# A change to a kernel

A Trainium2 kernel in raw Bass for eight cores. Each change is traced through the code before it is run; then its result is given, and at the end why.

## The inputs

From the reference program:

~~~python
kernel_name = 'mk_metaformer_d2_conv_nchw128_8f74b1'
~~~

The reference program's inputs, by name, type and shape, before any split over the cores:

~~~text
x: float32 [16, 128, 28, 28]
L0_conv_W: float32 [128, 128, 3, 3]
L0_ffn_sigma: float32 [16]
L0_ffn_phi: float32 [4096, 16]
L0_ffn_M_u: float32 [4, 3, 128, 128]
L0_ffn_M_phi_plus: float32 [4, 16, 128, 128]
L0_ffn_M_phi_minus: float32 [4, 16, 128, 128]
L0_ffn_log_weights: float32 [4]
L0_ffn_gumbel: float32 [4]
L1_conv_weights: float32 [128, 128, 3, 3]
L1_conv_bias: float32 [128]
L1_ffn_gate_w: float32 [64, 128]
L1_ffn_gate_b: float32 [64]
L1_ffn_weight1: float32 [64, 129, 512]
L1_ffn_weight2: float32 [64, 513, 128]
~~~

## The kernel

This version passes the check below. Parts that the changes do not touch are left out, as marked.

~~~python
from contextlib import ExitStack
import concourse.bass as bass
from concourse import mybir
F32 = mybir.dt.float32
BF16 = mybir.dt.bfloat16
ALU = mybir.AluOpType
ACT = mybir.ActivationFunctionType
AX_X = mybir.AxisListType.X
CORES = 8
IMAGES = 16
B, C, H, W = IMAGES // CORES, 128, 28, 28
T = H * W
HALF = T // 2
ROWS = H // 2
HP, WP = H + 2, W + 2
TAPS = 9
# ... lines 17 to 23 stand in the diff
PER_GROUP = C // GROUPS
SLOT_SETS = 4
N_OPT, K_F, N_LAG = 4, 16, 3
FRACS = (1, 2, 4, 8)
REACHES = (3, 0, T // 8), (2, T // 8, T // 4), (1, T // 4, T // 2), (0, T // 2, T)
NF = T // 2
PT, PN = 98, T // 2 // 98
SLOTS = 128 // K_F
MAT_PART = (0, 1, 2, 0, 1, 2, 0, 1)
HAT_PART = (0, 0, 0, 1, 1, 1, 2, 2)
MP = C * C // SLOTS
PIECES = 4
PIECE = MP // PIECES
MATRIX_STEPS = 7
QUAD = 4
CHUNK_QUADS = (14,) * 7
CHUNKS = len(CHUNK_QUADS)
ROW_GROUPS = (0, 1, 2), (3, 4), (5,), (6,)
EARLY_STORES = 2
IDFT_LOADS = (0, 1), (2, 3), (4, 5), (6,)
FMAX = QUAD * max(CHUNK_QUADS)
YB = 4
UC = 2 * 3 * B * 2 * QUAD
YR = 2 * B * 2 * QUAD
E, HID, O = 64, 512, 128
HC = HID // 128
TT, NT = 112, T // 112
EG = E // GROUPS
TE = 4
TSTEPS = EG // TE
# ... lines 54 to 56 left out
W1_LOADS = EG // W1_STEP
W1_PARTS = (EG * (TSTEPS - 1) // TSTEPS, EG // TSTEPS)
# ... lines 59 to 67 left out
class Tile:
    def __init__(self, j, tap, merged):
        self.j, self.tap, self.merged = j, tap, merged
        self.dy, self.dx = divmod(tap, 3)
        self.rows = slice(int(self.dy == 0), H - int(self.dy == 2))
        self.cols = slice(int(self.dx == 0), W - int(self.dx == 2))
# ... lines 74 to 83 left out
CUT_AT = {19: 0, 25: 1, 31: 2}
# ... lines 85 to 91 left out
def plan_steps():
    steps = list(zip(*(tiles_of_group(g) for g in range(GROUPS))))
    for first in range(0, STEPS, 2 * PLAN_STEPS):
        act, dve = 0.0, 0.0
        for n in range(first, first + PLAN_STEPS):
# ... lines 97 to 100 left out
            for t in tiles:
                if t.merged is not None:
                    dve += DVE_TILE + DVE_MERGE
            for t in tiles:
                if t.merged is None:
# ... lines 106 to 114 left out
def act_runs():
    on = {(t.j, t.tap, g) for tiles in DISTANCE_STEPS for g, t in enumerate(tiles) if t.on_act and t.j // PLAN_J % 2 == 0}
    runs = []
    for j, tap, g in sorted(on):
        if (j, tap, g - 1) not in on:
# ... lines 120 to 122 left out
            runs.append((slice(j, j + PLAN_J + 1, PLAN_J), tap, slice(g, stop)))
    return runs
class Mem:
    def __init__(self, nc, ctx, tag):
        self.nc, self.ctx, self.tag = nc, ctx, tag
    def sb(self, name, shape, dt=F32, side="left"):
        return self.ctx.enter_context(self.nc.sbuf_tensor(f"{self.tag}_{name}", shape, dt, side=side))
    def banks(self, name, n):
# ... lines 131 to 135 left out
    def sems(self, names):
        return [self.sem(s) for s in names.split()]
class Room:
    def __init__(self, at):
        self.at, self.used = at, 0
    def take(self, n):
        self.used += n
        return self.at[:, self.used - n:self.used]
def cols(h):
    return slice(h * HALF, (h + 1) * HALF)
def strip(i):
    return slice(i * STRIP, (i + 1) * STRIP)
def grid(ap):
    return ap.rearrange("p (h w) -> p h w", w=W)
def frame_inner(xpad):
    def inner(q):
        b, h = divmod(q, 2)
        return xpad[:, b, 1 + ROWS * h:1 + ROWS * (h + 1), 1:W + 1]
    return inner
def quarter(x, first=0):
    def at(q):
        b, h = divmod(q, 2)
        return x[:, b, first + h * HALF:first + (h + 1) * HALF]
    return at
def hold_clock(pe, const, bank, n):
    for _ in range(n):
        pe.matmul(bank[:, 0:C], const["mean"][:], const["mean"][:], start=True, stop=True)
class Norm:
    def __init__(self, nc, ctx, tag, const, eps, stat, source, inner, room=None):
        m = Mem(nc, ctx, tag)
        self.const, self.eps, self.stat, self.source, self.inner = const, eps, stat, source, inner
        if room is None:
            self.sq, self.sd = m.sb("sq", [128, QUARTERS, HALF])[:], m.sb("sd", [128, STRIP])[:]
# ... lines 169 to 176 stand in the diff
                pe.wait_ge(*image_in[q // 2])
            pe.matmul(self.stat[q][:, 0:HALF], self.const["mean"][:], self.source(q), start=True, stop=True).then_inc(self.mean_ok, 1)
    def pe_variances(self, pe):
        for q in range(QUARTERS):
            pe.wait_ge(self.squared, q + 1)
            for i in range(STRIPS):
                mm = pe.matmul(self.stat[0][RG * q:RG * (q + 1), 0:STRIP], self.const["gather"][:, RG - 1 - i:2 * RG - 1 - i],
                               self.sq[:, q, strip(i)], start=(i == 0), stop=(i == STRIPS - 1))
# ... lines 185 to 191 stand in the diff
                mm = pe.matmul(self.stat[q][:, strip(i)], self.const["spread"][rows, i], self.sd[rows], start=True, stop=True)
                if i == STRIPS - 1:
                    mm.then_inc(self.spread, 1)
    def act_squares(self, act):
        for q in range(QUARTERS):
            act.wait_ge(self.centred, q + 1)
            act.activation(grid(self.sq[:, q]), self.inner(q), ACT.Square).then_inc(self.squared, 1)
# ... lines 199 to 205 stand in the diff
            dve.tensor_tensor(self.inner(q), grid(self.source(q)), grid(self.stat[q][:, 0:HALF]), ALU.subtract).then_inc(self.centred, 1)
    def dve_scale(self, dve):
        for q in range(QUARTERS):
# ... lines 209 to 216 stand in the diff
        m = Mem(nc, ctx, "a")
        z = m.sb("z", [128, B, 1 + T + 1])
        w = m.sb("w", [128, PER_GROUP, TAPS, GROUPS])
        neg = m.sb("neg", [128, PER_GROUP, TAPS, GROUPS])
        over = m.sb("over", [128, PER_GROUP, TAPS, GROUPS])
        edges = m.sb("edges", [RG, T])
        sides = m.sb("sides", [RG, 4])
        selectors = m.sb("selectors", [128, PER_GROUP * PER_GROUP])
        signed_all = m.sb("signed_all", [128, 1])
        diff = m.sb("diff", [128, SLOT_SETS, GROUPS, B, T])
        col = m.sb("col", [128, 8])
        even, odd = (Room(mat[:, s].rearrange("p e d -> p (e d)").bitcast(F32)) for s in range(2))
        cand = even.take(N_OPT * 2 * PIECE).rearrange("p (n a c) -> p n a c", n=N_OPT, a=2)
        total = even.take(2 * PIECE).rearrange("p (a c) -> p a c", a=2)
        ab = even.take(2 * PIECE).rearrange("p (a c) -> p a c", a=2)
        mpart = even.take(3 * PIECE).bitcast(BF16).rearrange("p (s a c) -> p s a c", s=3, a=2)
        phi = even.take(2 * PN * RG)[0:PT].rearrange("p (o i r) -> p o i r", o=2, i=PN)
        signed_sum = even.take(C)
        edge_sum = even.take(C)[0:RG]
        row3 = odd.take(B * T).rearrange("p (b t) -> p b t", b=B)
        box = odd.take(B * T).rearrange("p (b t) -> p b t", b=B)
        dft = odd.take(2 * T)[0:PT].rearrange("p (o t) -> p o t", o=2)
        signed = odd.take(PER_GROUP * TAPS * GROUPS).rearrange("p (j t g) -> p j t g", t=TAPS, g=GROUPS)
        norm = Norm(nc, ctx, "an", const, 0, fp, quarter(x), lambda q: grid(quarter(z, 1)(q)), odd.take(QUARTERS * HALF + STRIP))
        ones = odd.take(C)
        logw, gum, soft, same = (odd.take(N_OPT) for _ in range(4))
        strips = dft, norm.sq[0:PT].rearrange("p (a h) t -> p a (h t)", a=2)
        acc = m.banks("acc", QUARTERS)
        w_in, ident_in, small_in, cand_in, const_ok, spread_ok = m.sems(
            "w_in ident_in small_in cand_in const_ok spread_ok")
        x_in = m.sems("x_in0 x_in1")
        step, gate_neg, exp_ok, sig_ok, framed, ones_ok, neg_ok, tables_ok = m.sems(
            "step gate_neg exp_ok sig_ok framed ones_ok neg_ok tables_ok")
        sum_copied, summed, phi_in, signs_ok, constants_ok, constants_taken, act_tile, dve_tile, set_free = m.sems(
            "sum_copied summed phi_in signs_ok constants_ok constants_taken act_tile dve_tile set_free")
        SIGNED, SIGN_SUMS = 1, 2 + GROUPS
        combined, cut, image_added = m.sems("combined cut image_added")
        strip_in = m.sems("strip_in0 strip_in1")
        strip_used, edges_ok = m.sems("strip_used edges_ok")
# ... lines 256 to 258 left out
        def image(t):
            return z[:, :, 1:1 + T].rearrange("p b (h w) -> p b h w", w=W)[
                :, :, t.rows.start + t.dy - 1:t.rows.stop + t.dy - 1, t.cols.start + t.dx - 1:t.cols.stop + t.dx - 1]
        def tile(n, g):
            return diff[:, n % SLOT_SETS, g]
        def placed(n, g, t):
            return tile(n, g).rearrange("p b (h w) -> p b h w", w=W)[:, :, t.rows, t.cols]
        @block.sync
        def _(sp):
            for b in range(B):
                sp.dma_start(x[:, b], dram["x"][:, b]).then_inc(x_in[b], 16)
            for dst, name in ((logw, "log_weights"), (gum, "gumbel"), (sig, "sigma")):
                sp.dma_start(dst[:], dram[name]).then_inc(small_in, 16)
            sp.dma_start(const["ident"][:], dram["ident"]).then_inc(ident_in, 16)
            sp.dma_start(w[:], dram["w0"]).then_inc(w_in, 16)
            def load_strip(i):
                if i >= 2:
                    sp.wait_ge(strip_used, i - 1)
                elif i == 1:
                    sp.wait_ge(norm.var_ok, 1)
                sp.dma_start(strips[i % 2], dram["dft"][:, :, i]).then_inc(strip_in[i % 2], 16)
            sp.dma_start(phi[:], dram["phi"]).then_inc(phi_in, 16)
            for piece in range(PIECES):
                part = slice(piece * PIECE, (piece + 1) * PIECE)
                if piece:
                    sp.wait_ge(combined, MATRIX_STEPS * (piece - 1) + 4)
                sp.dma_start(cand[:], dram["mat"][:, :, :, part]).then_inc(cand_in, 16)
# ... lines 286 to 289 left out
                sp.dma_start(dram["mat_parts"].rearrange("q k s a c -> (q k) s a c")[:, :, :, part], mpart[:])\
# ... lines 291 to 299 left out
        def _(pool):
            pool.memset(z[:, :, 0:1], 0.0).then_inc(framed, 1)
            pool.memset(z[:, :, T + 1:T + 2], 0.0).then_inc(framed, 1)
# ... lines 303 to 312 left out
        def _(act):
            act.wait_ge(gate_neg, 1)
            act.activation(soft[:], soft[:], ACT.Exp, bias=col[:, 1:2]).then_inc(exp_ok, 1)
# ... lines 316 to 320 left out
            act.wait_ge(norm.normed, QUARTERS)
            act.wait_ge(neg_ok, 1)
            for n, tiles in enumerate(DISTANCE_STEPS):
                piece, at = matrix_place(n)
                if at in CUT_AT:
                    part = CUT_AT[at]
                    act.wait_ge(combined, MATRIX_STEPS * piece + 5 + part)
                    if piece and part == 0:
                        act.wait_ge(parts_stored, 16 * piece)
                    act.activation(mpart[:, part], ab[:], ACT.Copy).then_inc(cut, 1)
                if n == SUMS_STEP - 1:
                    act.activation(row3[:], z[:, :, 1:1 + T], ACT.Copy).then_inc(sum_copied, 1)
                if n == SUMS_STEP + 2:
                    act.wait_ge(summed, 2)
                    act.activation(box[:], row3[:], ACT.Copy).then_inc(sum_copied, 1)
                if n >= SLOT_SETS:
                    act.wait_ge(set_free, n - SLOT_SETS + 1)
                for g, t in enumerate(tiles):
                    if t.on_act:
                        act.activation(placed(n, g, t), image(t), ACT.Relu, bias=neg[:, t.j, t.tap, g:g + 1]).then_inc(act_tile, 1)
# ... lines 341 to 345 left out
        def _(dve):
            count = [0]
            def then(ins):
                count[0] += 1
                ins.then_inc(step, 1)
                dve.wait_ge(step, count[0])
            dve.memset(const["mean"][:], 1.0 / C).then_inc(const_ok, 1)
# ... lines 353 to 355 left out
            dve.memset(const["gather"][:, RG - 1:RG], 1.0 / C).then_inc(const_ok, 1)
# ... lines 357 to 359 left out
            dve.tensor_scalar(col[:, 1:2], col[:, 0:1], -1.0, None, ALU.mult).then_inc(gate_neg, 1)
# ... lines 361 to 364 left out
                dve.tensor_copy(const["spread"][rows], const["ident"][rows, RG * q:RG * q + STRIPS, None].to_broadcast([RG, STRIPS, C]))\
                   .then_inc(spread_ok, 1)
            dve.wait_ge(w_in, 16)
            dve.tensor_scalar(neg[:], w[:], -1.0, None, ALU.mult).then_inc(neg_ok, 1)
            norm.dve_invert(dve)
            dve.wait_ge(exp_ok, 1)
# ... lines 371 to 385 left out
            def sum_step(i):
                if i < 2:
                    dve.wait_ge(sum_copied, 1)
                    dst = row3[:].rearrange("p b (h w) -> p b h w", w=W)
# ... lines 390 to 396 left out
                if i % 2:
                    dve.wait_ge(summed, i)
                dve.tensor_tensor(to, to, of, ALU.add).then_inc(summed, 1)
            def edges_step(i):
                table = edges[:].rearrange("r (h w) -> r h w", w=W)
                taps = const["ident"][0:RG, 0:TAPS].rearrange("r (y x) -> r y x", x=3)
                if i == 0:
                    dve.memset(edges[:], 0.0).then_inc(edges_ok, 1)
                    for k, its in enumerate((taps[:, 0, :], taps[:, 2, :], taps[:, :, 0], taps[:, :, 2])):
                        dve.tensor_reduce(sides[:, k:k + 1], its, AX_X, ALU.add).then_inc(edges_ok, 1)
# ... lines 407 to 414 left out
            def signs_step(g):
                if g == 0:
                    dve.wait_ge(tables_ok, 4)
                    dve.tensor_tensor(signed[:], signed[:], w[:], ALU.mult).then_inc(signs_ok, 1)
                    dve.wait_ge(signs_ok, SIGNED)
                    dve.tensor_scalar(over[:], signed[:], 0.0, None, ALU.max).then_inc(signs_ok, 1)
                dve.tensor_reduce(signed_sum[:, g * PER_GROUP:(g + 1) * PER_GROUP], signed[:, :, :, g], AX_X, ALU.add).then_inc(signs_ok, 1)
            def matrix_step(piece, i):
                done = MATRIX_STEPS * piece + i
                if i == 0:
                    dve.wait_ge(cand_in, 16 * (piece + 1))
                if done:
                    dve.wait_ge(combined, done)
# ... lines 428 to 437 left out
                else:
                    part = i - N_OPT - 1
                    dve.wait_ge(cut, 3 * piece + part + 1)
# ... lines 441 to 443 left out
            done = 0
            for n, tiles in enumerate(DISTANCE_STEPS):
                if n >= SLOT_SETS:
                    dve.wait_ge(set_free, n - SLOT_SETS + 1)
                elif n == 0:
                    dve.wait_ge(norm.normed, QUARTERS)
                mine = sorted((t.merged is None, g) for g, t in enumerate(tiles) if not t.on_act)
                made = {}
                for _, g in mine:
# ... lines 453 to 456 left out
                    else:
                        dve.tensor_scalar(tile(n, g), z[:, :, t.dx:t.dx + T], scalar, None, ALU.max).then_inc(dve_tile, 1)
                    done += 1
                    made[g] = done
                for alone, g in mine:
                    if not alone:
# ... lines 463 to 465 left out
                        under = tile(n, g)[:, :, W:T]
# ... lines 467 to 477 left out
                if n == EDGES_STEP + 2:
# ... lines 479 to 481 left out
                    dve.tensor_copy(edge_sum[:].rearrange("p (g j) -> p j g", g=GROUPS),
                                    fp[2][0:RG, 0:C].rearrange("p (j g) -> p j g", g=GROUPS)).then_inc(constants_taken, 1)
# ... lines 484 to 490 left out
        def _(pe):
# ... lines 492 to 495 left out
            pe.wait_ge(spread_ok, QUARTERS)
# ... lines 497 to 499 left out
            for n, tiles in enumerate(DISTANCE_STEPS):
                if n == EDGES_STEP:
                    pe.wait_ge(ones_ok, 1)
                    pe.wait_ge(signs_ok, SIGN_SUMS)
                    pe.matmul(fp[1][:, 0:1], signed_sum[:], ones[:, 0:1], start=True, stop=True, skip_group_check=True).then_inc(constants_ok, 1)
# ... lines 505 to 509 left out
                if n >= EDGES_STEP + 8 and n % 8 == EDGES_STEP % 8 and (n - EDGES_STEP) // 8 - 1 < QUARTERS:
                    q = (n - EDGES_STEP) // 8 - 1
                    b, h = divmod(q, 2)
                    pe.wait_ge(summed, 4)
# ... lines 514 to 542 left out
def chunk_table(tab, n):
    first = sum(CHUNK_QUADS[:n])
    return tab[:, first:first + CHUNK_QUADS[n]]
def spectral_forward(nc, dram, const, gates, reach, hats, tab, tab_out, x, fp):
    PAD = N_LAG - 1
    wts, hard, sig = gates["wts"], gates["hard"], gates["sig"]
    with ExitStack() as ctx:
# ... lines 550 to 552 left out
        kept = m.sb("kept", [128, B, 2, NF])
# ... lines 554 to 558 left out
        turned = m.banks("turned", 2 * B)
        arp = turned
        norm = Norm(nc, ctx, "bn", const, 1, turned, quarter(x), lambda q: grid(quarter(us, PAD)(q)))
        fwd = [turned, fp]
        dft_in, mu_in, hat_taken, hats_cut, hats_left, hats_stored, hats_in, step, muw_ok = m.sems(
            "dft_in mu_in hat_taken hats_cut hats_left hats_stored hats_in step muw_ok")
        turn_ok, turn_taken, ar_ok, fwd_ok, kept_ok, sums_ok, table_ok, padded = m.sems(
# ... lines 566 to 599 left out
        def _(pe):
# ... lines 601 to 604 left out
            for k in range(B):
                pe.wait_ge(norm.normed, QUARTERS)
                for p in range(2):
                    for s in range(2):
                        for c in range(PN // 2):
                            first = PAD + 4 * PT * c + 2 * s + p
                            at = (2 * s + c) * C
                            mm = pe.transpose(turned[2 * k + p][0:PT, at:at + C], us[:, k, first:first + 4 * PT - 3:4], const["ident"][:])
                    mm.then_inc(turn_ok, 1)
            pe.wait_ge(turn_taken, 2 * B)
# ... lines 615 to 633 left out
        def _(act):
            act.wait_ge(hat_taken, 1)
            act.activation(hpart[:, 0], hat[:], ACT.Copy).then_inc(hats_cut, 1)
            norm.act_squares(act)
            for part in range(1, 3):
                act.wait_ge(hats_left, part)
                act.activation(hpart[:, part], hat[:], ACT.Copy).then_inc(hats_cut, 1)
# ... lines 641 to 643 left out
            for n in range(2 * B):
                k, p = divmod(n, 2)
                act.wait_ge(turn_ok, n + 1)
                act.activation(ut[:, k, p].rearrange("t s i c -> t (s i c)"), turned[n][0:PT, :], ACT.Copy).then_inc(turn_taken, 1)
            for k in range(B):
                for p in range(2):
                    act.wait_ge(fwd_ok, 2 * k + p + 1)
                    act.activation(kept[:, k, p], fwd[k][2 * p][:, 0:NF], ACT.Copy).then_inc(kept_ok, 1)
                for p in range(2):
                    act.wait_ge(sums_ok, 2 * k + p + 1)
                    act.activation(columns(k, p, 1, 1), columns(k, p, 0, 0), ACT.Copy)
                    act.activation(columns(k, p, 0, 1), columns(k, p, 1, 0), ACT.Copy, scale=-1.0).then_inc(table_ok, 1)
        @block.vector
        def _(dve):
            count = [0]
            def then(ins):
                count[0] += 1
                ins.then_inc(step, 1)
                dve.wait_ge(step, count[0])
            dve.tensor_scalar(hat[:], fp[0][:, 0:NF], sig[:, 0:1], None, ALU.mult).then_inc(hat_taken, 1)
            norm.dve_centre(dve)
            for part in range(2):
                dve.wait_ge(hats_cut, part + 1)
                dve.tensor_tensor(hat[:], hat[:], hpart[:, part], ALU.subtract).then_inc(hats_left, 1)
# ... lines 668 to 680 left out
            for k in range(B):
                for p in range(2):
                    dve.wait_ge(kept_ok, 2 * k + p + 1)
                    for ri in range(2):
                        to = columns(k, p, ri, 0)
                        dve.tensor_tensor(to[:, LOW], half(k, p, 0, ri, False), half(k, p, 1, ri, False), ALU.add)
                        if p == 0 and ri == 0:
                            first, less = half(k, p, 0, 0, True), half(k, p, 1, 0, True)
                        else:
                            first, less = (half(k, p, s, 1 if p == 0 else 1 - ri, True) for s in (1, 0))
                        v = dve.tensor_tensor(to[:, HIGH], first, less, ALU.subtract)
                    v.then_inc(sums_ok, 1)
            for q in range(QUARTERS):
                k, h = divmod(q, 2)
                dve.wait_ge(ar_ok, q + 1)
                for i, lo, hi in REACHES:
                    if lo // HALF == h:
                        own = x[:, k, lo:hi]
# ... lines 699 to 704 left out
def store_rows(eng, dram, yc, n, y, quads, y_out):
    rows = dram["yt"][n, y].rearrange("f j e -> (f j) e")
    wide, each = quads, YR // QUAD * quads
    for f in range(QUAD):
        first = RG * quads * (f // wide)
        own = yc[y][first + f:first + RG * quads:QUAD, f % wide * C:(f % wide + 1) * C]
        eng.dma_start(rows[f * each:(f + 1) * each], own).then_inc(y_out, 16)
# ... lines 712 to 716 left out
def spectral_apply(nc, dram, hats, mat, mat_in, tab, tab_out, gf1, spare, ys, yc_last, idft, rows_in, last_out, idft_in):
    EQ = 4
    NQ = C // EQ
    GB = 4
    SETS = 2 * CHUNKS
    with ExitStack() as ctx:
# ... lines 723 to 728 left out
        g_made, g_act, g_dve, y_made, y_act, y_dve, applied, late_out = m.sems("g_made g_act g_dve y_made y_act y_dve applied late_out")
        uc_in = m.sems("uc_in0 uc_in1")
# ... lines 731 to 734 left out
        def pieces(n):
# ... lines 736 to 779 left out
        def _(pool):
# ... lines 781 to 784 left out
            for chunks, there in zip(IDFT_LOADS, idft_in):
                part = slice(chunks[0], chunks[-1] + 1)
                pool.wait_ge(g_made, (SETS - 1) * NQ - (-part.stop * 2 * T // (EQ * C)))
                pool.dma_start(idft[:, part], dram["idft"][:, part]).then_inc(there, 16)
        @block.tensor
        def _(pe):
            def make(s, q):
# ... lines 792 to 795 left out
                step = s * NQ + q
                if step >= GB:
                    pe.wait_ge(g_dve if q % 2 else g_act, (step - GB) // 2 + 1)
# ... lines 799 to 803 left out
            def apply(s, y, quads, ri, columns):
# ... lines 805 to 808 left out
                first, last = columns.start == 0, columns.stop == quads * C
# ... lines 810 to 819 left out
                for g in range(GROUPS):
                    quad, own = own_quad(y, quads, g)
                    own, wide = ri * nf + QUAD * quad + own, quads
# ... lines 823 to 839 left out
        def take(eng, copy, mine, g_taken, y_taken):
            def matrices(s, q):
                n, odd = divmod(s, 2)
                nf = QUAD * CHUNK_QUADS[n]
                if q == mine:
                    if s == 1:
                        eng.wait_ge(tab_out, 16 * (CHUNKS - 2))
                        eng.wait_ge(uc_copied, 2)
                    if s >= 2:
                        eng.wait_ge(applied, s - 1)
                eng.wait_ge(g_made, s * NQ + q + 1)
                out = by_column(odd, nf)[:, q * EQ:(q + 1) * EQ]
                copy(out, gp[:, q % GB, 0:EQ * 2 * nf].rearrange("p (e f) -> p e f", e=EQ)).then_inc(g_taken, 1)
            def results(n, y, quads):
                last = n == CHUNKS - 1
                if last:
                    eng.wait_ge(g_made, (SETS - 1) * NQ)
                elif uses(n, y):
                    eng.wait_ge(y_out[y], 16 * QUAD * uses(n, y))
                banks = banks_of(n)
                if (y, quads) == banks[-1]:
                    eng.wait_ge(applied, 2 * n + 2)
                else:
                    eng.wait_ge(y_made, sum(len(banks_of(i)) - 1 for i in range(n)) + y + 1)
                to, of = (yc_last if last else yc)[y][:, 0:quads * C], yp[:, y, 0:quads * C]
                copy(to.rearrange("p (f e) -> p f e", f=quads), of.rearrange("p (e f) -> p f e", f=quads)).then_inc(y_taken, 1)
            for q in range(mine, NQ, 2):
                matrices(0, q)
            for s in range(SETS):
                n, odd = divmod(s, 2)
                mine_left = [(y, quads) for y, quads in banks_of(n) if odd and y % 2 == mine]
                for q in range(mine, NQ, 2):
                    if s + 1 < SETS:
                        matrices(s + 1, q)
                    if mine_left and q >= max(p[4] for p in pieces(n) if p[0] == mine_left[0][0]):
                        results(n, *mine_left.pop(0))
                for y, quads in mine_left:
                    results(n, y, quads)
        @block.scalar
        def _(act):
            take(act, lambda o, i: act.activation(o, i, ACT.Copy), 0, g_act, y_act)
        @block.vector
        def _(dve):
            take(dve, dve.tensor_copy, 1, g_dve, y_dve)
def load_experts(eng, dram, w1, w1_in, loads, first=0):
    for i in loads:
        to, of = ((i - n) * W1_STEP for n in (first, 0))
        eng.dma_start(w1[:, to:to + W1_STEP], dram["w1"][:, of:of + W1_STEP]).then_inc(w1_in[i], 16)
def inverse_and_conv(nc, dram, const, reach, x, ys, yc_last, idft, rows_in, last_out, idft_in, room, gate, gate_in,
                     w1a, w1b, w1_in, w2a, w2_in):
    with ExitStack() as ctx:
# ... lines 891 to 893 left out
        bias = m.sb("bias", [128, 1])
        inv = m.banks("inv", 2 * B)
        norm = Norm(nc, ctx, "cn", const, 0, m.banks("stat", QUARTERS), quarter(x), frame_inner(xpad), room)
        acc = inv
        inv_ok, restored, conv_ok, w_in, framed = m.sems("inv_ok restored conv_ok w_in framed")
        last = CHUNKS - 1
        block = ctx.enter_context(nc.Block())
        def store_last(eng, first):
            for y, quads in banks_of(last)[EARLY_STORES + first::2]:
                store_rows(eng, dram, yc_last, last, y, quads, last_out)
        @block.sync
        def _(sp):
            store_last(sp, 1)
            sp.dma_start(w[:], dram["w_conv"]).then_inc(w_in, 16)
            sp.dma_start(bias[:], dram["b_conv"]).then_inc(w_in, 16)
            for dst, name in zip(gate, ("gate_w", "gate_b")):
                sp.dma_start(dst, dram[name]).then_inc(gate_in, 16)
# ... lines 911 to 923 left out
        def _(pe):
            def back(k, p, n):
                used = 2 * QUAD * CHUNK_QUADS[n]
                return pe.matmul(inv[2 * k + p][:, 0:HALF], ys[0:used, n, B * p + k], idft[0:used, n, p],
                                 start=(n == 0), stop=(n == last))
            for group, chunks in enumerate(ROW_GROUPS):
                pe.wait_ge(rows_in[group], 16 * 2 * len(chunks))
                for n in chunks:
                    for load, its in enumerate(IDFT_LOADS):
# ... lines 933 to 944 left out
            for q in range(QUARTERS):
                b, h = divmod(q, 2)
                pe.wait_ge(norm.normed, 2 * b + 2)
                for tap in range(TAPS):
                    dy, dx = divmod(tap, 3)
                    r0 = h * ROWS + dy
                    mm = pe.matmul(acc[q][:, 0:HALF], w[:, tap], xpad[:, b, r0:r0 + ROWS, dx:dx + W],
                                   start=(tap == 0), stop=(tap == TAPS - 1))
                mm.then_inc(conv_ok, 1)
        @block.scalar
        def _(act):
            store_last(act, 0)
            norm.act_squares(act)
            norm.act_roots(act)
        @block.vector
        def _(dve):
            for k in range(B):
                for p in range(2):
                    dve.wait_ge(inv_ok, 2 * k + p + 1)
                    for i, lo, hi in REACHES:
                        own = x[:, k, lo + p:hi:2]
                        v = dve.scalar_tensor_tensor(own, inv[2 * k + p][:, lo // 2:hi // 2], reach[:, i:i + 1], own, ALU.mult, ALU.add)
                    v.then_inc(restored, 1)
            norm.dve_centre(dve)
            norm.dve_invert(dve)
            norm.dve_scale(dve)
            dve.wait_ge(w_in, 32)
            for q in range(QUARTERS):
                dve.wait_ge(conv_ok, q + 1)
                dve.scalar_tensor_tensor(quarter(x)(q), acc[q][:, 0:HALF], bias[:, 0:1], quarter(x)(q), ALU.add, ALU.add)
def layer1_route(nc, dram, const, x, probs, px, room, gate, gate_in, w2b, w2_in):
    with ExitStack() as ctx:
# ... lines 977 to 983 stand in the diff
        lgp = m.banks("lgp", 2)
# ... lines 985 to 994 stand in the diff
        def _(sp):
            for i in range(2):
                if i == 1:
                    sp.wait_ge(norm.spread, QUARTERS)
# ... lines 999 to 1005 stand in the diff
            norm.pe_means(pe)
            norm.pe_variances(pe)
            norm.pe_spreads(pe)
            pe.wait_ge(gate_in, 32)
            pe.wait_ge(norm.normed, QUARTERS)
            for h in range(2):
# ... lines 1012 to 1080 stand in the diff
    LOADS = W2_LOADS * TSTEPS
    TURN_AT = EG * 3 // 4
    with ExitStack() as ctx:
        m = Mem(nc, ctx, "ce")
        b1 = m.sb("b1", [128, HID])
        b2 = m.sb("b2", [128, O])
        hid = m.sb("hid", [128, HID])
        ht = m.sb("ht", [128, 2, HC, 128 + RG])
        pick = m.sb("pick", [128, TE, SHIFT + B * E])
        et = m.sb("et", [128, O])
        hp = m.banks("hp", 2)
        tp = m.banks("tp", 1)[0]
        op = m.banks("op", TSTEPS)
        et_p = m.banks("et", 1)[0]
        b1_in, b2_in, biased, gelu_ok, turn_ok, ht_ok, ht_pad, out_ok, eo_ok, picked, et_ok, sum_ok, added, out = m.sems(
            "b1_in b2_in biased gelu_ok turn_ok ht_ok ht_pad out_ok eo_ok picked et_ok sum_ok added out")
        w1_used, pick_zero, pick_ok = m.sems("w1_used pick_zero pick_ok")
        block = ctx.enter_context(nc.Block())
        eo = px[:].rearrange("p g e c -> p (g e c)").rearrange("p (t n) -> p t n", t=TSTEPS)
        acc = [hp[0], tp, op[0], op[1]]
        later = w1a[:].rearrange("p e g h -> p (e g h)").rearrange("p (i g c n) -> p i g c n", g=GROUPS, c=HALF_C, n=TE * O)
        def w2(load, i):
            if load < W2_LOADS:
                return w2a[:, load, :, i], w2_in[load], 16
# ... lines 1105 to 1108 left out
        def store(eng, first):
            for q in range(first, QUARTERS, 2):
# ... lines 1111 to 1113 left out
        def _(sp):
# ... lines 1115 to 1125 left out
            sp.wait_ge(out, 16 * QUARTERS)
        @block.gpsimd
        def _(pool):
            pool.memset(ht[:, :, :, 128:128 + RG], 0.0).then_inc(ht_pad, 1)
            pool.memset(pick[:], 0.0).then_inc(pick_zero, 1)
            pool.wait_ge(pick_zero, 1)
            for e in range(TE):
                pool.tensor_copy(pick[:, e, SHIFT:].rearrange("p (k g i) -> p k g i", k=B, g=GROUPS)[:, :, :, e],
                                 const["ident"][:].rearrange("p (g i k) -> p k g i", g=GROUPS, k=B)[:, :, :, e]).then_inc(pick_ok, 1)
        @block.tensor
        def _(pe):
            def turn(half):
                pe.wait_ge(gelu_ok, half + 1)
                if half:
                    pe.wait_ge(ht_ok, half)
                for c in range(HC):
                    mm = pe.transpose(tp[:, c * 128:(c + 1) * 128], hid[:, c:HID:HC], const["ident"][:])
                mm.then_inc(turn_ok, 1)
            def own_rows(t):
                if t == 0:
                    pe.wait_ge(pick_ok, TE)
                pe.wait_ge(eo_ok, t + 1)
                for e in range(TE):
                    first = SHIFT - TE * t
                    mm = pe.matmul(et_p[:, 0:O], pick[:, e, first:first + B * E], eo[:, t, e * O:(e + 1) * O],
                                   start=(t == 0 and e == 0), stop=(t == TSTEPS - 1 and e == TE - 1))
                if t == TSTEPS - 1:
                    mm.then_inc(picked, 1)
            for e in range(EG):
                if e % W1_STEP == 0:
                    pe.wait_ge(w1_in[e // W1_STEP], 16)
                if e == TURN_AT:
                    turn(0)
                w1, at = (w1a, e) if e < W1_PARTS[0] else (w1b, e - W1_PARTS[0])
                half, i = divmod(e, EG // 2)
                for g in range(GROUPS):
                    mm = pe.matmul(hp[half][RG * g:RG * (g + 1), :], px[:, g, e], w1[:, at, g], start=(i == 0), stop=(i == EG // 2 - 1))
                if e % W1_STEP == W1_STEP - 1:
                    mm.then_inc(w1_used, 1)
            pe.wait_ge(ht_pad, 1)
            for t in range(TSTEPS):
                half = t // (TSTEPS // 2)
                if t == 1:
                    turn(1)
# ... lines 1170 to 1183 stand in the diff
                k, h = divmod(q, 2)
                rows = slice(E * k, E * (k + 1))
                pe.matmul(acc[q][:, 0:HALF], et[rows], probs[rows, cols(h)], start=True, stop=True).then_inc(sum_ok, 1)
        @block.scalar
        def _(act):
            for half in range(2):
                act.wait_ge(biased, half + 1)
                act.activation(hid[:], hid[:], ACT.Gelu).then_inc(gelu_ok, 1)
                act.wait_ge(turn_ok, half + 1)
                act.activation(ht[:, half, :, 0:128], tp[:].rearrange("p (c k) -> p c k", c=HC), ACT.Copy).then_inc(ht_ok, 1)
            store(act, 1)
        @block.vector
        def _(dve):
            dve.wait_ge(b1_in, 16)
            for half in range(2):
                dve.wait_ge(w1_used, (half + 1) * EG // 2 // W1_STEP)
                if half:
                    dve.wait_ge(turn_ok, half)
                dve.tensor_tensor(hid[:], hp[half][:], b1[:], ALU.add).then_inc(biased, 1)
            for t in range(TSTEPS):
                dve.wait_ge(out_ok, t + 1)
                dve.tensor_copy(eo[:, t], op[t][:]).then_inc(eo_ok, 1)
            dve.wait_ge(b2_in, 16)
            dve.wait_ge(picked, 1)
            dve.tensor_tensor(et[:], et_p[:, 0:O], b2[:], ALU.add).then_inc(et_ok, 1)
            for q in range(QUARTERS):
                dve.wait_ge(sum_ok, q + 1)
                dve.tensor_tensor(quarter(x)(q), acc[q][:, 0:HALF], quarter(x)(q), ALU.add).then_inc(added, 1)
def build(nc, dram):
    with ExitStack() as ctx:
        m = Mem(nc, ctx, "k")
        spread = m.sb("spread", [128, QUARTERS * STRIPS, C])[:]
        const = {"ident": m.sb("ident", [128, 128]), "mean": m.sb("mean", [128, 128]), "eps": m.sb("eps", [128, 2]),
                 "gather": m.sb("gather", [128, 2 * RG - 1]), "spread": spread[:, 0:STRIPS]}
        x = m.sb("x", [128, B, T])
        parts_stored, last_out = m.sems("parts_stored last_out")
        rows_in = [m.sem(f"rows_in{i}") for i in range(len(ROW_GROUPS))]
        idft_in = [m.sem(f"idft_in{i}") for i in range(len(IDFT_LOADS))]
        mat_in = m.sems("mat_in0 mat_in1")
# ... lines 1223 to 1228 left out
        fp = fp_mem.banks("fp", QUARTERS)
        mat = m.sb("mat", [128, 2, C, C], BF16)
        layer0_distance(nc, dram, const, gates, x, fp, parts_stored, mat, mat_in)
        even, odd = (mat[:, s].rearrange("p e d -> p (e d)").bitcast(F32) for s in range(2))
        after = Room(even)
        ys = after.take(CHUNKS * 2 * B * C)[0:2 * FMAX].rearrange("p (n w e) -> p n w e", n=CHUNKS, w=2 * B)
        yc_last = [after.take(512) for _ in banks_of(CHUNKS - 1)]
        idft = odd[0:2 * FMAX, 0:CHUNKS * T].rearrange("p (n r t) -> p n r t", n=CHUNKS, r=2)
        with ExitStack() as hats_ctx:
            mh = Mem(nc, hats_ctx, "h")
            hats = mh.sb("hats", [128, 2, T], BF16)
# ... lines 1240 to 1242 left out
            spectral_forward(nc, dram, const, gates, reach, hats, tab, tab_out, x, fp)
            fp_ctx.close()
            spare = Room(spread[:, STRIPS:].rearrange("p r c -> p (r c)"))
# ... lines 1246 to 1248 left out
        w2a = even.rearrange("p (i g c n) -> p i g c n", i=W2_LOADS, g=GROUPS, c=HC // W2_LOADS)
        px = m.sb("px", [128, GROUPS, EG, RG])
        room = px[:].rearrange("p g e c -> p (g e c)")
        gate = room[:, QUARTERS * HALF + STRIP:QUARTERS * HALF + STRIP + E], m.sb("gate_b", [128, 1])[:]
        gate_in = m.sem("gate_in")
        inverse_and_conv(nc, dram, const, reach, x, ys, yc_last, idft, rows_in, last_out, idft_in, room, gate, gate_in,
                         w1a, w1b, w1_in, w2a, w2_in)
        probs = m.sb("probs", [128, T])
        strip_shape = [128, GROUPS, TE * O]
        w2b = [m.sb("w2b", strip_shape)[:], spread.rearrange("p r c -> p (r c)").rearrange("p (g n) -> p g n", g=GROUPS)]
        layer1_route(nc, dram, const, x, probs, px, room, gate, gate_in, w2b, w2_in)
        layer1_experts(nc, dram, const, px, w1a, w1b, w1_in, w2a, w2b, w2_in, probs, x)
def _transform_tables(np):
    t = np.arange(T)
    f = np.arange(NF)
    angle = 2.0 * np.pi * np.outer(t, 2 * f + 1) / (2 * 2 * T)
    re, im = np.cos(angle), -np.sin(angle)
    fwd = np.stack([re, im], axis=1)
    fwd = fwd.reshape(PN, PT, 2, T).transpose(1, 2, 0, 3)
    inv = np.zeros((2 * FMAX, CHUNKS, 2, HALF))
    for n, nq in enumerate(CHUNK_QUADS):
        for i in range(nq):
            y, g = divmod(i, GROUPS)
            groups = min(GROUPS, max(CHUNK_QUADS) - GROUPS * y)
            for r, part in enumerate((re, im)):
                for k in range(QUAD):
                    row = r * QUAD * nq + GROUPS * QUAD * y + groups * k + g
                    inv[row, n] = part[:, chunk_start(n) + QUAD * i + k].reshape(HALF, 2).T * (2.0 / T)
    return np.ascontiguousarray(fwd, np.float32), np.ascontiguousarray(inv, np.float32)
def _layouts(np, x, L0_conv_W, L0_ffn_sigma, L0_ffn_phi, L0_ffn_M_u, L0_ffn_M_phi_plus, L0_ffn_M_phi_minus,
# ... lines 1279 to 1283 left out
    shared = {
        "w0": L0_conv_W.reshape(GROUPS, PER_GROUP, C, TAPS).transpose(2, 1, 3, 0),
        "ident": np.eye(128, dtype=np.float32),
        "sigma": np.tile(L0_ffn_sigma, SLOTS).reshape(128, 1),
        "phi": np.tile(L0_ffn_phi[:T].reshape(PN, PT, 2, K_F).transpose(1, 2, 0, 3), RG // K_F),
# ... lines 1289 to 1296 left out
        "gate_w": L1_ffn_gate_w.T,
        "gate_b": np.tile(L1_ffn_gate_b, 2).reshape(128, 1),
        "w1": w1[:, :C].reshape(GROUPS, EG, C, HID).transpose(2, 1, 0, 3),
# ... lines 1300 to 1325 left out
~~~

## The check

Each version is built for the chip and then run in the instruction-level simulator with its race detector on. The run must end, and the outputs must be finite and agree with the reference within bounds. A version can fail by a data race, a semaphore race, a deadlock, NaN or inf, wrong values, a read of memory that it has not written, or a refusal by the build. The simulator fills memory that was never written with NaN and refuses most reads of bytes that still belong to an earlier tile. The race detector takes semaphore waits and drains, with what follows from them, as order. Queue order serves between TensorE's matmuls and transposes, except in the row-tile case below; on another engine it does not order a compute instruction's write after an earlier compute instruction's read, whatever the distance. It also counts as data races, when nothing orders them, two engines on one PSUM bank and 32-partition quadrant, reads included; two matmuls from different row tiles of one tiling mode into one bank and quadrant; and two Pool instructions in which different Q7 cores both read or both write the same 16 partitions, the cores being counted from each operand's start partition. A wait on an engine's compute instruction covers its earlier compute instructions. Most reads of SBUF or PSUM bytes last written under another tensor's name are refused, padding included.

## Change 1, to the kernel above

~~~diff
--- before.py
+++ after.py
@@ -17,7 +17,7 @@
 QUARTERS = 2 * B
 EPS_C, EPS_T = 1e-6, 1e-5
 RG = 32
-HOLD_START, HOLD_NORM, HOLD_MAX, HOLD_TURN = 9, 4, 17, 5
+HOLD_START, HOLD_NORM, HOLD_MAX, HOLD_TURN, HOLD_LATE = 9, 4, 10, 3, (10, 0, 6, 5)
 STRIPS = 4
 STRIP = HALF // STRIPS
 GROUPS = 4
@@ -169,8 +169,9 @@
         else:
             self.sq = room[:, 0:QUARTERS * HALF].rearrange("p (q t) -> p q t", q=QUARTERS)
             self.sd = room[:, QUARTERS * HALF:QUARTERS * HALF + STRIP]
-        self.mean_ok, self.centred, self.squared, self.var_ok, self.sd_ok, self.rs_ok, self.spread, self.normed = m.sems(
-            "mean_ok centred squared var_ok sd_ok rs_ok spread normed")
+        self.mean_ok, self.centred, self.squared, self.var_ok, self.spread, self.normed = m.sems(
+            "mean_ok centred_inverted squared_rooted var_ok spread normed")
+        self.rooted, self.inverted = (self.squared, QUARTERS + 1), (self.centred, QUARTERS + 1)
     def pe_means(self, pe, image_in=None):
         for q in range(QUARTERS):
             if image_in and q % 2 == 0:
@@ -185,7 +186,7 @@
         mm.then_inc(self.var_ok, 1)
         hold_clock(pe, self.const, self.stat[QUARTERS - 1], HOLD_NORM)
     def pe_spreads(self, pe):
-        pe.wait_ge(self.rs_ok, 1)
+        pe.wait_ge(*self.inverted)
         for i in range(STRIPS):
             for q in range(QUARTERS):
                 rows = slice(RG * q, RG * (q + 1))
@@ -199,7 +200,7 @@
     def act_roots(self, act):
         act.wait_ge(self.var_ok, 1)
         act.activation(self.sd, self.stat[0][:, 0:STRIP], ACT.Sqrt, bias=self.const["eps"][:, self.eps:self.eps + 1])\
-           .then_inc(self.sd_ok, 1)
+           .then_inc(self.squared, 1)
     def dve_centre(self, dve):
         for q in range(QUARTERS):
             dve.wait_ge(self.mean_ok, q + 1)
@@ -209,8 +210,8 @@
             dve.wait_ge(self.spread, q + 1)
             dve.tensor_tensor(self.inner(q), self.inner(q), grid(self.stat[q][:, 0:HALF]), ALU.mult).then_inc(self.normed, 1)
     def dve_invert(self, dve):
-        dve.wait_ge(self.sd_ok, 1)
-        dve.reciprocal(self.sd, self.sd).then_inc(self.rs_ok, 1)
+        dve.wait_ge(*self.rooted)
+        dve.reciprocal(self.sd, self.sd).then_inc(self.centred, 1)
 def layer0_distance(nc, dram, const, gates, x, fp, parts_stored, mat, mat_in):
     wts, hard, sig = gates["wts"], gates["hard"], gates["sig"]
     with ExitStack() as ctx:
@@ -977,7 +978,7 @@
         m = Mem(nc, ctx, "cr")
         z = m.sb("z", [128, B, T])
         zt = m.sb("zt", [TT, B, NT, C])
-        col = m.sb("col", [128, 4])
+        col = m.sb("col", [128, 8])
         top = m.sb("top", [128, 8])
         carry = m.sb("carry", [128, 2])
         turned = m.psum("turned", 4)
@@ -985,10 +986,14 @@
         sum_p = m.banks("sum", 1)[0]
         gw, gb = gate
         norm = Norm(nc, ctx, "ctn", const, 1, [turned[:, q] for q in range(QUARTERS)], quarter(x), lambda q: grid(quarter(z)(q)), room)
-        lg, rest = (norm.sq.rearrange("p q t -> p (q t)")[:, i * T:(i + 1) * T] for i in range(2))
-        pt = z[0:TT].rearrange("p b t -> p (b t)")[:, 0:NT * B * E].rearrange("p (i e) -> p i e", i=NT)
-        logits_ok, biased, neg_ok, exp_ok, step, kept = m.sems("logits_ok biased neg_ok exp_ok step kept")
-        turn_ok, turn_taken, summed, px_zero = m.sems("turn_ok turn_taken summed px_zero")
+        FIRST = 4
+        rest = norm.sq.rearrange("p q t -> p (q t)")[:, 0:T]
+        under = Room(z[:].rearrange("p b t -> p (b t)"))
+        pt = under.take(NT * B * E)[0:TT].rearrange("p (i e) -> p i e", i=NT)
+        diag, scales = under.take(B * E), under.take(B * E)
+        logits_ok, neg_ok, exp_ok, step, kept, diag_ok, scales_made, scales_ok = m.sems(
+            "logits_ok neg_ok exp_ok step kept diag_ok scales_made scales_ok")
+        turn_ok, turn_taken, pt_ok, pt_act, pt_dve, summed, px_zero = m.sems("turn_ok turn_taken pt_ok pt_act pt_dve summed px_zero")
         pr = probs
         block = ctx.enter_context(nc.Block())
         @block.sync
@@ -999,7 +1004,7 @@
                 sp.dma_start(w2b[i], dram["w2"][:, W2_LOADS, :, i]).then_inc(w2_in[W2_LOADS + i], 16)
         @block.gpsimd
         def _(pool):
-            pool.wait_ge(kept, 1)
+            pool.wait_ge(kept, 2)
             pool.memset(px[:], 0.0).then_inc(px_zero, 1)
         @block.tensor
         def _(pe):
@@ -1012,69 +1017,87 @@
                 for k in range(B):
                     mm = pe.matmul(lgp[h][E * k:E * (k + 1), 0:HALF], gw, z[:, k, cols(h)], start=True, stop=True)
                 mm.then_inc(logits_ok, 1)
-            def turn(banks, source):
-                for i in range(NT):
-                    mm = pe.transpose(turned[0:TT, banks + i // 4, (i % 4) * C:(i % 4 + 1) * C], source[:, i * TT:(i + 1) * TT],
-                                      const["ident"][:])
-                mm.then_inc(turn_ok, 1)
+            def turn(source, first, pieces, done):
+                for i in pieces:
+                    mm = pe.transpose(turned[0:TT, first + i // FIRST, i % FIRST * C:(i % FIRST + 1) * C],
+                                      source[:, i * TT:(i + 1) * TT], const["ident"][:])
+                mm.then_inc(done, 1)
             for k in range(B):
-                turn(2 * k, z[:, k])
+                turn(z[:, k], 2 * k, range(NT), turn_ok)
             hold_clock(pe, const, sum_p, HOLD_MAX)
-            pe.wait_ge(kept, 1)
             pe.wait_ge(turn_taken, 1)
-            turn(0, pr[:])
+            for part, pieces in enumerate((range(FIRST), range(FIRST, NT))):
+                pe.wait_ge(kept, part + 1)
+                turn(pr, 0, pieces, pt_ok)
             hold_clock(pe, const, sum_p, HOLD_TURN)
-            pe.wait_ge(turn_taken, 3)
-            for k in range(B):
-                for i in range(NT):
-                    mm = pe.matmul(sum_p[:, E * k:E * (k + 1)], zt[:, k, i], pt[:, i, E * k:E * (k + 1)],
-                                   start=(i == 0), stop=(i == NT - 1))
-            mm.then_inc(summed, 1)
+            pe.wait_ge(turn_taken, 2)
+            for copied, pieces in ((pt_act, range(FIRST)), (pt_dve, range(FIRST, NT))):
+                pe.wait_ge(copied, 1)
+                for k in range(B):
+                    for i in pieces:
+                        mm = pe.matmul(sum_p[:, E * k:E * (k + 1)], zt[:, k, i], pt[:, i, E * k:E * (k + 1)],
+                                       start=(i == 0), stop=(i == NT - 1), skip_group_check=True)
+                    if i == NT - 1:
+                        mm.then_inc(summed, 1)
+                if copied is pt_act:
+                    pe.wait_ge(diag_ok, 1)
+                    pe.matmul(lgp[0][:, 0:B * E], const["mean"][:], diag, start=True, stop=True).then_inc(scales_made, 1)
         @block.scalar
         def _(act):
             norm.act_squares(act)
             norm.act_roots(act)
-            act.wait_ge(gate_in, 32)
+            act.activation(col[:, 7:8], const["eps"][:, 0:1], ACT.Exp)
+            act.wait_ge(neg_ok, 1)
             for h in range(2):
-                act.wait_ge(logits_ok, h + 1)
-                a = act.activation(lg[:, cols(h)], lgp[h][:, 0:HALF], ACT.Identity, bias=gb)
-            a.then_inc(biased, 1)
-            def take(dst, banks, n):
-                act.wait_ge(turn_ok, n)
-                act.activation(dst[:, 0:4].rearrange("p i c -> p (i c)"), turned[0:TT, banks], ACT.Copy)
-                act.activation(dst[:, 4:NT].rearrange("p i c -> p (i c)"), turned[0:TT, banks + 1, 0:(NT - 4) * C], ACT.Copy)\
+                act.activation(pr[:, cols(h)], lgp[h][:, 0:HALF], ACT.Exp, bias=col[:, 3:4], accum_out=col[:, 4 + h:5 + h]).then_inc(exp_ok, 1)
+            for k in range(B):
+                act.wait_ge(turn_ok, k + 1)
+                act.activation(zt[:, k, 0:FIRST].rearrange("p i c -> p (i c)"), turned[0:TT, 2 * k], ACT.Copy)
+                act.activation(zt[:, k, FIRST:NT].rearrange("p i c -> p (i c)"), turned[0:TT, 2 * k + 1, 0:(NT - FIRST) * C], ACT.Copy)\
                    .then_inc(turn_taken, 1)
-            act.wait_ge(neg_ok, 1)
-            act.activation(pr[:], lg, ACT.Exp, bias=col[:, 1:2], accum_out=col[:, 2:3]).then_inc(exp_ok, 1)
-            for k in range(B):
-                take(zt[:, k], 2 * k, k + 1)
-            take(pt, 0, 3)
+            act.wait_ge(pt_ok, 1)
+            act.activation(pt[:, 0:FIRST].rearrange("p i c -> p (i c)"), turned[0:TT, 0], ACT.Copy).then_inc(pt_act, 1)
+            act.wait_ge(scales_made, 1)
+            act.activation(scales, lgp[0][:, 0:B * E], ACT.Copy).then_inc(scales_ok, 1)
         @block.vector
         def _(dve):
             norm.dve_centre(dve)
             norm.dve_invert(dve)
             norm.dve_scale(dve)
-            dve.wait_ge(biased, 1)
             count = [0]
             def then(ins):
                 count[0] += 1
                 ins.then_inc(step, 1)
                 dve.wait_ge(step, count[0])
-            then(dve.tensor_reduce(col[:, 0:1], lg, AX_X, ALU.max))
-            dve.tensor_scalar(col[:, 1:2], col[:, 0:1], -1.0, None, ALU.mult).then_inc(neg_ok, 1)
-            dve.wait_ge(exp_ok, 1)
-            then(dve.reciprocal(col[:, 3:4], col[:, 2:3]))
-            then(dve.tensor_scalar(pr[:], pr[:], col[:, 3:4], None, ALU.mult))
+            for h in range(2):
+                dve.wait_ge(logits_ok, h + 1)
+                v = dve.tensor_reduce(col[:, h:h + 1], lgp[h][:, 0:HALF], AX_X, ALU.max)
+            then(v)
+            dve.wait_ge(gate_in, 32)
+            then(dve.scalar_tensor_tensor(col[:, 2:3], col[:, 0:1], col[:, 1:2], gb, ALU.max, ALU.add))
+            dve.scalar_tensor_tensor(col[:, 3:4], col[:, 2:3], -1.0, gb, ALU.mult, ALU.add).then_inc(neg_ok, 1)
+            dve.wait_ge(exp_ok, 2)
             dve.memset(carry[:, 0:1], 0.0)
             then(dve.max(top[:], pr[:]))
             dve.memset(carry[:, 1:2], 0.0)
             then(dve.match_replace(rest, top[:], pr[:], 0.0))
-            dve.tensor_tensor(pr[:], pr[:], rest, ALU.subtract).then_inc(kept, 1)
-            dve.wait_ge(summed, 1)
+            for part in (slice(0, FIRST * TT), slice(FIRST * TT, T)):
+                dve.tensor_tensor(pr[:, part], pr[:, part], rest[:, part], ALU.subtract).then_inc(kept, 1)
+            then(dve.tensor_tensor(col[:, 0:1], col[:, 4:5], col[:, 5:6], ALU.add))
+            then(dve.reciprocal(col[:, 1:2], col[:, 0:1]))
+            dve.wait_ge(turn_ok, B)
+            dve.tensor_scalar(diag, const["ident"][:], col[:, 1:2], float(C), ALU.mult, ALU.mult).then_inc(diag_ok, 1)
+            dve.wait_ge(pt_ok, 2)
+            dve.tensor_copy(pt[:, FIRST:NT].rearrange("p i c -> p (i c)"), turned[0:TT, 1, 0:(NT - FIRST) * C]).then_inc(pt_dve, 1)
+            dve.tensor_scalar(pr[:], pr[:], col[:, 1:2], None, ALU.mult)
             dve.wait_ge(px_zero, 1)
+            dve.wait_ge(scales_ok, 1)
             for k in range(B):
-                dve.tensor_copy(px[:].rearrange("p g e c -> p g (e c)")[:, :, k:k + (EG - 1) * (RG + B) + 1:RG + B],
-                                sum_p[:, E * k:E * (k + 1)].rearrange("p (g e) -> p g e", g=GROUPS))
+                dve.wait_ge(summed, k + 1)
+                own = slice(E * k, E * (k + 1))
+                dve.tensor_tensor(px[:].rearrange("p g e c -> p g (e c)")[:, :, k:k + (EG - 1) * (RG + B) + 1:RG + B],
+                                  sum_p[:, own].rearrange("p (g e) -> p g e", g=GROUPS), scales[:, own].rearrange("p (g e) -> p g e", g=GROUPS),
+                                  ALU.mult)
 def layer1_experts(nc, dram, const, px, w1a, w1b, w1_in, w2a, w2b, w2_in, probs, x):
     SHIFT = TE * (TSTEPS - 1)
     HALF_C = HC // W2_LOADS
@@ -1170,14 +1193,16 @@
                 pe.wait_ge(ht_ok, half + 1)
                 for c in range(HC):
                     weights, there, count = w2(W2_LOADS * t + c // HALF_C, c % HALF_C)
+                    if t and c == HC - 1:
+                        own_rows(t - 1)
+                    if t == TSTEPS - 1:
+                        hold_clock(pe, const, hp[1], HOLD_LATE[c])
                     pe.wait_ge(there, count)
                     for g in range(GROUPS):
                         first = RG * g + B * TE * t
                         mm = pe.matmul(op[t][RG * g:RG * (g + 1), :], ht[:, half, c, first:first + RG], weights[:, g],
                                        start=(c == 0), stop=(c == HC - 1))
                 mm.then_inc(out_ok, 1)
-                if t:
-                    own_rows(t - 1)
             own_rows(TSTEPS - 1)
             pe.wait_ge(et_ok, 1)
             for q in range(QUARTERS):
~~~

### Trace

1. Hunks, in order.
 - Constants: `HOLD_MAX` 17 to 10, `HOLD_TURN` 5 to 3, new `HOLD_LATE`.
 - `Norm`: `sd_ok` folded into `squared`, `rs_ok` into `centred`; `rooted` and `inverted` wait for count 5. `pe_spreads`, `act_roots`, `dve_invert` follow.
 - `layer1_route` set-up: `col` becomes 8 wide, `lg` goes, `rest` moves to columns 0:784 of `sq`, and `pt`, `diag`, `scales` lie in `z`; new semaphores.
 - Pool: waits `kept` 2 before clearing `px`.
 - TensorE: `pr` turned in two parts into `turned` banks 0 and 1, sums in two phases in `sum_p`, a scale matmul into `lgp[0]`.
 - ScalarE: Exp straight from `lgp`, copies of `pt` and `scales`.
 - VectorE: maximum from PSUM, late normalisation, `px` per image after `summed` k+1.
 - `layer1_experts`: `own_rows(t - 1)` moved ahead of the last `c`; holds on `hp[1]`.

2. Norm counters. `act_squares` raises `squared` to 1, 2, 3, 4 and `act_roots` raises it to 5, all on ScalarE. `pe_variances` waits for q+1, at most 4. `dve_invert` waits for 5. On VectorE, `dve_centre` gives 1 to 4 and the reciprocal 5; `pe_spreads` waits for 5. Could a square stand in for the root? Only four squares exist, so 5 requires the root. The counters have one incrementing engine each and are sound.

3. Room in `z`. NT = 784/112 = 7, so `pt` takes 7·128 = 896 columns on 112 partitions, `diag` 896:1024 and `scales` 1024:1152; `z` has 1568. Does any of these overwrite `z` before TensorE has turned it? `dve.wait_ge(turn_ok, B)` precedes `diag`; `pt_ok`, which follows both turns on TensorE, precedes both `pt` copies; `scales_made` precedes `scales`. ScalarE's own earlier reads of `z` come back to it through `squared`, TensorE, VectorE and `kept`. Every read of these views has its bytes written under `z`. Closed.

4. `px` room. `rest` covers columns 0:784 of `sq`, last read by the variance matmuls, which `var_ok`, `rooted` and the later waits put before `match_replace`. `gw` lies at 1666:1730 and is last read before `logits_ok` 2. Pool's `pool.wait_ge(kept, 2)` comes after the second subtract, hence after all reads of `rest`. `sd` reads are covered by `norm.spread` 4, which `dve_scale` waits for. The memset is ordered.

5. Softmax. The first `scalar_tensor_tensor` gives max(col0, col1) + gb in column 2; the second gives -(max + gb) + gb in column 3, which is -max. The gate bias is constant along a row and cancels in exp(logit + gb - max - gb), so the exponentials are the right ones. `gate_in` 32 precedes the read of `gb`, and `then` orders columns 0, 1 and 2. The two accumulator outputs go to columns 4 and 5, read after `exp_ok` 2. ScalarE reads `lgp` after `neg_ok`, which follows both VectorE reductions, so these readers do not meet in a bank. VectorE on `lgp[0]` beside TensorE on `lgp[1]` is two banks.

6. Scale matmul. `diag` is ident · (1/sum) · 128 and `mean` is 1/128, so column n of the output is 1/sum of row n on every partition. It overwrites `lgp[0]` after `diag_ok`, and VectorE had waited `exp_ok` 2 before that. Values and order hold.

7. Turns of `pr`. Part 1 is columns 0:448, pieces 0 to 3 in bank 0; part 2 is 448:784, pieces 4 to 6 in bank 1. `turn_taken` 1 says ScalarE has emptied banks 0 and 1. ScalarE then reads bank 0 while TensorE writes bank 1, and VectorE reads bank 1 only after `pt_ok` 2. The scaling of `pr` in place also follows `pt_ok` 2, which follows both subtracts and the transposes reading them. Closed.

8. The sums, run by hand. Phase 1, after `pt_act`: k=0 with i=0..3 into `sum_p[:, 0:64]`, start at i=0; k=1 with i=0..3 into `sum_p[:, 64:128]`, start again at i=0. Then the scale matmul. Phase 2, after `pt_dve`: k=0 with i=4, 5, 6, no start, `summed` to 1 on i=6; then k=1 with i=4, 5, 6, `summed` to 2.
 Does the second start spare the first group? The Trainium skill's PSUM page states that `first_mm` clears the written bits over the whole 2 KiB bank in the quadrants written, and that a matmul without it overwrites where the bit is clear. Both groups write all 128 partitions of one bank. So k=0, i=4 overwrites the partial sum of pieces 0 to 3, and image 0 keeps only tokens 448 to 783. `skip_group_check=True` silences a check and does not restore the bits. This is a value fault; its size against the bounds cannot be read off the printed lines.

9. The readers of `sum_p`. VectorE's loop does `dve.wait_ge(summed, k + 1)` and then a `tensor_tensor` reading `sum_p[:, own]`. For k=0 it proceeds at `summed` 1. What is TensorE still due to do then? k=1's matmuls with i=4, 5, 6, into columns 64:128 of the same bank, on all four quadrants. Columns differ, but the PSUM page says two engines collide by bank and quadrant, whichever bytes they touch, and the check counts that as a data race.
 Could another wait cover those three matmuls? `px_zero` comes from Pool, after `kept` 2. `scales_ok` comes from ScalarE after `scales_made`, incremented by the scale matmul that TensorE issues before phase 2. `pt_ok` is earlier still. In the other direction, TensorE has no wait between k=0, i=6 and k=1, i=4: `pe.wait_ge(copied, 1)` stands outside the k loop. Nothing orders the VectorE read with those writes. The removed code had one `summed` increment after both images and so did not have this overlap.

10. `px` operands. One input is PSUM and one SBUF, so the one-PSUM-input rule holds; the output is the cleared `px` under its own name. Legal.

11. Experts. For t=1, c=3, `own_rows(0)` waits `eo_ok` 1, given after VectorE copies `op[0]`, released by `out_ok` 1; no cycle. The order of accumulation into `et_p` stays t=0..3 with a single start. The holds run at t=3 with counts 10, 0, 6, 5 on `hp[1]`, whose reader finished before `turn(1)`'s `gelu_ok` 2. `acc` does not use `hp[1]`. Closed.

12. Weighing. Two faults stand. The `sum_p` read after `summed` 1 is unordered with k=1's last three matmuls in the same bank and quadrants on every schedule, and the detector meets it during the run. The lost partial sum of image 0 would show only when outputs are compared, and only if large enough. The build shows no refusal and no wait cycle appears. The forecast is a data race, a PSUM bank conflict on `sum_p` between VectorE and TensorE.

Verdict before the run: it fails with a data race (chance of passing: 4 in 100).

### Result

The version failed with a data race.

~~~text
PsumBankConflict: PSUM bank conflict (core 0): DVE READ(cr_sum0) and the earlier PE WRITE(cr_sum0) both use PSUM bank 6, partitions 0-31, and nothing orders them: the earlier instruction is PE instruction #7071 and engine DVE is only synchronized with PE instructions through #7068.
Prior Instruction I-12019 :  PE Matmult out=[dt.float32@cr_sum0_set+64:[[512, 128], [1, 64]]] in=[dt.float32@cr_z_set+832:[[1568, 112], [1, 64]], dt.float32@cr_zt_set+1664:[[1792, 112], [1, 128]]] start_tensor_calc=False stop_tensor_calc=True tile_size=(128, 128) tile_position=(0, 0)  update:S[cr_summed]++1
Current Instruction I-12096 : DVE TensorTensor wait:S[cr_summed]>=1 out=[dt.float32@k_px_set:[[2048, 128], [512, 4], [34, 16]]] in=[dt.float32@cr_sum0_set:[[512, 128], [1, 64]], dt.float32@cr_z_set+1024:[[1568, 128], [1, 64]]] op=AluOpType.mult 
~~~

## Trying a fix

Step 9 found the race: I-12096 is VectorE's read of `sum_p` columns 0:64 after `summed` 1, I-12019 the write that ends image 1 in columns 64:128 of bank 6. Step 8's second start in that bank also loses a partial sum. One bank per image cures both and keeps the per-image waits.

~~~diff
--- before.py
+++ after.py
@@ -984,5 +984,5 @@
         turned = m.psum("turned", 4)
         lgp = m.banks("lgp", 2)
-        sum_p = m.banks("sum", 1)[0]
+        sum_p = m.banks("sum", B)
         gw, gb = gate
         norm = Norm(nc, ctx, "ctn", const, 1, [turned[:, q] for q in range(QUARTERS)], quarter(x), lambda q: grid(quarter(z)(q)), room)
@@ -1025,10 +1025,10 @@
             for k in range(B):
                 turn(z[:, k], 2 * k, range(NT), turn_ok)
-            hold_clock(pe, const, sum_p, HOLD_MAX)
+            hold_clock(pe, const, sum_p[0], HOLD_MAX)
             pe.wait_ge(turn_taken, 1)
             for part, pieces in enumerate((range(FIRST), range(FIRST, NT))):
                 pe.wait_ge(kept, part + 1)
                 turn(pr, 0, pieces, pt_ok)
-            hold_clock(pe, const, sum_p, HOLD_TURN)
+            hold_clock(pe, const, sum_p[0], HOLD_TURN)
             pe.wait_ge(turn_taken, 2)
             for copied, pieces in ((pt_act, range(FIRST)), (pt_dve, range(FIRST, NT))):
@@ -1036,6 +1036,6 @@
                 for k in range(B):
                     for i in pieces:
-                        mm = pe.matmul(sum_p[:, E * k:E * (k + 1)], zt[:, k, i], pt[:, i, E * k:E * (k + 1)],
-                                       start=(i == 0), stop=(i == NT - 1), skip_group_check=True)
+                        mm = pe.matmul(sum_p[k][:, E * k:E * (k + 1)], zt[:, k, i], pt[:, i, E * k:E * (k + 1)],
+                                       start=(i == 0), stop=(i == NT - 1))
                     if i == NT - 1:
                         mm.then_inc(summed, 1)
@@ -1097,5 +1097,5 @@
                 own = slice(E * k, E * (k + 1))
                 dve.tensor_tensor(px[:].rearrange("p g e c -> p g (e c)")[:, :, k:k + (EG - 1) * (RG + B) + 1:RG + B],
-                                  sum_p[:, own].rearrange("p (g e) -> p g e", g=GROUPS), scales[:, own].rearrange("p (g e) -> p g e", g=GROUPS),
+                                  sum_p[k][:, own].rearrange("p (g e) -> p g e", g=GROUPS), scales[:, own].rearrange("p (g e) -> p g e", g=GROUPS),
                                   ALU.mult)
 def layer1_experts(nc, dram, const, px, w1a, w1b, w1_in, w2a, w2b, w2_in, probs, x):
~~~

After `summed` 1 TensorE writes only `sum_p[1]`, while VectorE reads `sum_p[0]`; each start clears only its own image's bank. The new cost is one PSUM bank: `turned` 4, `lgp` 2 and `sum` 2 make exactly 8. The group check is on again, and groups interleaved over separate banks already pass it in `inverse_and_conv`. What remains is a fault that the race hid, in the changed routing or in `layer1_experts`; the trace found those orders closed. Chance of passing: 88 in 100.

The patched version passed the check.

The run confirms that the patched version passes the check; it was not run on a chip. The patch cures the overlap and, by the zero-region rule, the lost partial sum, which no run tested alone. Nor was the removal of `skip_group_check=True` tested alone. No wait was added and the per-image counts stay; the price is one more PSUM bank, which fills all eight.

## Why change 1 failed

The deciding rule stands in the check and on the Trainium skill's PSUM page: engines collide by bank and 32-partition quadrant, not by address. The old kernel also had one bank for both images, but its single `summed` came after both, and each image's group was complete before the next `start`.

A chip can be harmed, where the two accesses overlap in time: the page measures `PSUM_COLLISION` and wrong data for a TensorE write against a VectorE read.

The trace in hindsight. The forecast was right. Step 9 decided it: it names the multiply at `summed` 1, the three k=1 matmuls still due and the shared bank, and rules out `px_zero`, `scales_ok` and `pt_ok` as cover. Step 8's second fault follows from the zero-region rule; its effect on the values was never run.

To carry over. When one completion count over several accumulation groups is split into a count per group, check whether the groups share a PSUM bank and quadrant: the reader of the first then races with the writes of the next unless something orders them, and a second `start` there clears the first group's bits, which loses its partial sum if its accumulation is still open.
